# A change to a kernel

A Trainium2 kernel in raw Bass. Each change is traced through the code before it is run; then its result is given, and at the end why.

## The inputs

From the reference program:

~~~python
kernel_name = 'mk_conv_preact_d2_conv_nhwc64_85dc10'
_drawn_inputs = setup_inputs
def setup_inputs(seed: int = 0):
    np.random.seed(seed)
    _w = jnp.asarray
    def _rec_inputs():
        import jax
        import jax.numpy as jnp
        _gk = jax.random.key(seed)
        x = -0.000125 + 0.9999 * jax.random.normal(jax.random.fold_in(_gk, 1), (8, 256, 256, 64), jnp.float32)
        return x
    x = _rec_inputs()
    def _L0_conv_setup():
        import jax, jax.numpy as jnp
        import numpy as np
        MODES = 16
        DIMS = 2
        WIDTH = 64
        key = jax.random.key(seed)
        k1, k2, k3, k4 = jax.random.split(key, 4)
        scale = 1.0 / (np.sqrt(2.0) * WIDTH * WIDTH)
        bound = np.sqrt(1.0 / WIDTH)
        x = jax.random.normal(k1, (8, 256, 256, WIDTH), dtype=jnp.float32)
        conv = scale * jax.random.normal(k2, (2, MODES, MODES, WIDTH, WIDTH), dtype=jnp.float32)
        skip_kernel = jax.random.uniform(k3, (WIDTH, WIDTH), minval=-bound, maxval=bound, dtype=jnp.float32)
        skip_bias = jax.random.uniform(k4, (WIDTH,), minval=-bound, maxval=bound, dtype=jnp.float32)
        return {'x': x, 'conv': conv, 'skip_kernel': skip_kernel, 'skip_bias': skip_bias}
    _L0_conv_all = _L0_conv_setup()
    _L0_conv_in = {k: v for k, v in _L0_conv_all.items() if k in ('conv', 'skip_kernel', 'skip_bias', )}
    del _L0_conv_all
    def _L1_conv_setup():
        import jax, jax.numpy as jnp
        import numpy as np
        def _complex_matmul_2d(a, w):
            wr, wi = (w[..., 0], w[..., 1])
            ar, ai = (jnp.real(a), jnp.imag(a))
            out_r = jnp.einsum('bixy,ioxy->boxy', ar, wr) - jnp.einsum('bixy,ioxy->boxy', ai, wi)
            out_i = jnp.einsum('bixy,ioxy->boxy', ai, wr) + jnp.einsum('bixy,ioxy->boxy', ar, wi)
            return out_r + 1j * out_i
        key = jax.random.key(seed)
        ks = jax.random.split(key, 5)
        B, M, N, C, NM = (16, 256, 256, 64, 32)
        x = jax.random.normal(ks[0], (B, M, N, C), dtype=jnp.float32)
        fw_scale = 1.0 / (C * C) ** 0.5 * 0.5
        fw1 = jax.random.normal(ks[1], (C, C, NM, NM, 2), dtype=jnp.float32) * fw_scale
        fw2 = jax.random.normal(ks[2], (C, C, NM, NM, 2), dtype=jnp.float32) * fw_scale
        W = jax.random.normal(ks[3], (C, C), dtype=jnp.float32) * (1.0 / C ** 0.5)
        b = jnp.zeros((C,), dtype=jnp.float32)
        return {'x': x, 'fw1': fw1, 'fw2': fw2, 'W': W, 'b': b}
    _L1_conv_all = _L1_conv_setup()
    _L1_conv_in = {k: v for k, v in _L1_conv_all.items() if k in ('fw1', 'fw2', 'W', 'b', )}
    del _L1_conv_all
    return {
        "x": x,
        "L0_conv_conv": _L0_conv_in["conv"],
        "L0_conv_skip_kernel": _L0_conv_in["skip_kernel"],
        "L0_conv_skip_bias": _L0_conv_in["skip_bias"],
        "L1_conv_fw1": _L1_conv_in["fw1"],
        "L1_conv_fw2": _L1_conv_in["fw2"],
        "L1_conv_W": _L1_conv_in["W"],
        "L1_conv_b": _L1_conv_in["b"],
    }
def setup_inputs(seed=0):
    import zlib
    import numpy as np
    out = dict(_drawn_inputs(seed))
    spreads = {'L1_conv_b': (0.0, 0.1)}
    factors = {'L0_conv_conv': 200.0, 'L1_conv_fw1': 200.0, 'L1_conv_fw2': 200.0, 'L1_conv_W': 200.0}
    for name, (base, spread) in spreads.items():
        noise = np.random.default_rng([zlib.crc32(name.encode()), seed]).standard_normal(out[name].shape)
        drawn = base * np.exp(spread * noise) if base else spread * noise
        out[name] = jnp.asarray(drawn.astype(out[name].dtype))
    for name, factor in factors.items():
        out[name] = (out[name] * factor).astype(out[name].dtype)
    return out
~~~

## The kernel

This version passes the check below. Parts that the changes do not touch are left out, as marked.

~~~python
from contextlib import ExitStack
import numpy as np
import concourse.bass as bass
from concourse import mybir
F32 = mybir.dt.float32
F16 = mybir.dt.float16
ALU = mybir.AluOpType
ACT = mybir.ActivationFunctionType
AX = mybir.AxisListType
N = 256
C = 64
P = 128
HALVES = N // P
K0 = 16
K1 = 32
EPS = 1e-5
CW = 16
QUADS = 4
ROW_W = 8
TURN_C = 4
COLUMN_K = 8
KC = 4
OH = C // 2
class Memory:
    def __init__(self, nc):
        self.nc, self.stack = nc, ExitStack()
    def sb(self, name, shape, dt=F32):
        return self.stack.enter_context(self.nc.sbuf_tensor(name, shape, dt))
    def ps(self, name, shape, dt=F32):
        return self.stack.enter_context(self.nc.psum_tensor(name, shape, dt))
    def sem(self, name):
        return self.stack.enter_context(self.nc.semaphore(name))
# ... lines 33 to 36 left out
def load_constants(nc, pairs):
    with Memory(nc) as m:
        landed = m.sem("constants_landed")
        with nc.Block() as block:
            @block.sync
            def _(sp):
# ... lines 43 to 56 stand in the diff
        column_ps = [m.ps(f"column_ps{i}", [P, COLUMN_K, C]) for i in range(2)]
        landed = [[m.sem(f"stage_landed{s}_{i}") for i in range(QUADS)] for s in range(2)]
# ... lines 59 to 65 left out
        turn_taken = [m.sem("turn_taken_act"), m.sem("turn_taken_dve")]
        columns_ready = m.sem("columns_ready")
# ... lines 68 to 80 stand in the diff
                image(2 * n + 1, 1, True, False)
                image(2 * n + 2, 0, True, False)
            image(B - 1, 1, True, True)
        @block.sync
        def _(sp):
            with sp.Fori(0, B) as b:
                for t in range(STEPS):
                    for i in range(QUADS):
                        hh, blk = divmod(i, 2)
                        sp.wait_ge(low, (b * STEPS + t) * QUADS + i + 1)
# ... lines 91 to 97 left out
        def _(act):
# ... lines 99 to 103 left out
            def take_rows(b, parity, t, lag):
# ... lines 105 to 108 left out
                nc.scalar.activation(rows[parity][:, :, j:j + ROW_W], row_ps[0][:, :, :].rearrange("p w c -> p c w"),
                                     ACT.Copy).then_inc(rows_taken[0], 1)
            def take_turn(b, s):
# ... lines 112 to 115 left out
                nc.scalar.activation(turned[:, :, c:c + TURN_C], turn_ps[0][:, :, :].rearrange("p c n -> p n c"),
                                     ACT.Copy).then_inc(turn_taken[0], 1)
            def take_columns(b):
# ... lines 119 to 135 stand in the diff
                    nb, nt = next_step(b, t)
# ... lines 137 to 146 left out
                    if lag and 2 * t + 1 < TURN_STEPS:
                        take_turn(b - 1, 2 * t + 1)
# ... lines 149 to 167 stand in the diff
            dve.sem_inc(gram_taken, 1)
            dve.sem_inc(modes_taken, 2)
            for i in range(2):
                dve.sem_inc(rows_taken[i], 1)
                dve.sem_inc(turn_taken[i], 1)
            dve.sem_inc(parts_used, 2)
            dve.sem_inc(columns_ready, 1)
            for i in range(2):
                dve.sem_inc(columns_taken[i], 1)
# ... lines 177 to 188 left out
            def take_turn(b, s):
# ... lines 190 to 193 left out
                nc.vector.tensor_copy(turned[:, :, c:c + TURN_C],
                                      turn_ps[1][:, :, :].rearrange("p c n -> p n c")).then_inc(turn_taken[1], 1)
# ... lines 196 to 199 left out
            def take_columns(b):
# ... lines 201 to 210 stand in the diff
                    ahead = not (last and t + 1 == STEPS)
# ... lines 212 to 223 left out
                    if lag and 2 * t + 1 < TURN_STEPS:
                        take_turn(b - 1, 2 * t + 1)
# ... lines 226 to 232 stand in the diff
            take_gram(B - 1)
# ... lines 234 to 240 stand in the diff
                pe.wait_ge(rows_taken[half], b * STEPS + t + 1)
# ... lines 242 to 310 left out
            pe.sem_inc(turn_ready, 2 * TURN_STEPS)
# ... lines 312 to 319 left out
def fw_slot(weights, f):
# ... lines 321 to 333 stand in the diff
        means = m.sb("means", [P, 2, B])
# ... lines 335 to 359 stand in the diff
        sums_ready = m.sem("sums_ready")
        means_ready = m.sem("means_ready")
# ... lines 362 to 373 stand in the diff
        U_ready = m.sem("U_ready")
        U_taken = m.sem("U_taken")
# ... lines 376 to 379 left out
        plane_taken = m.sem("plane_taken")
# ... lines 381 to 404 stand in the diff
                for r in range(2):
                    sp.dma_start(
# ... lines 407 to 412 stand in the diff
            for g in range(2):
                for first, row, plane in ((0, 0, g), (1, K0, g + 1)):
                    sp.wait_ge(plane_split, 2 * (plane + 1))
                    for part in range(2):
                        sp.dma_start(planes_d[:, :, part, g, row:row + K0 - first, :].rearrange("b y k c -> b y (k c)"),
# ... lines 418 to 458 stand in the diff
                    act.wait_ge(plane_ready, t + 1)
# ... lines 460 to 466 stand in the diff
            def step(ins):
# ... lines 468 to 487 stand in the diff
            for b in range(B):
                ins = nc.vector.tensor_tensor(scratch[:, b, :], products[:, b, :], w["eye_twice"][:, :], ALU.mult)
# ... lines 490 to 510 stand in the diff
            for d in range(2):
                rows = slice(d * C, (d + 1) * C)
                ins = nc.vector.scalar_tensor_tensor(out=mixed_in[rows, 0, d, :], in0=shift[rows, :], scalar=float(N),
# ... lines 514 to 527 stand in the diff
            for t in range(BANKS):
                for n in pieces_of(t):
                    dve.wait_ge(xm_high, n + 1)
                    v = xm_parts[n % 2]
# ... lines 532 to 564 stand in the diff
            step(nc.vector.tensor_tensor(flat(S_real), flat(S_real), flat(S_weighted), ALU.mult))
# ... lines 566 to 590 stand in the diff
            nc.tensor.matmul(ps_small[0:C, 64:64 + B], w["skip"][0:C, :], shift[0:C, :],
                             start=True, stop=True).then_inc(const_ready, 1)
            pe.wait_ge(A_ready, 1)
            for b in range(B):
                last = nc.tensor.matmul(ps_products[0:C, b * C:(b + 1) * C], products[0:C, b, :], A[0:C, b, :],
# ... lines 596 to 610 stand in the diff
                k = t * MB // MC
                if t * MB % MC == 0:
                    pe.wait_ge(weights_landed[k % 2], 32 * (k // 2 + 1))
# ... lines 614 to 621 stand in the diff
                    if j == MB - 1:
# ... lines 623 to 628 left out
            for b in range(B):
                last = nc.tensor.matmul(ps_small[0:C, 128 + b:129 + b], scratch[0:C, b, :], w["ones"][0:C, 0:1],
                                        start=True, stop=True)
# ... lines 632 to 648 stand in the diff
COS_0, SIN_0 = ROWS_1, ROWS_1 + K0
ROWS = ROWS_1 + 2 * K0 - 1
# ... lines 651 to 657 left out
PARTS_IN = 8
def relay_part(copy, D, by_channel, n):
    part = slice(n * C // PARTS_IN, (n + 1) * C // PARTS_IN)
    v = by_channel[:, part, :]
    for dst, src in ((v[:, :, S1], D[:, SIN_1:ROWS_1, part]), (v[:, :, C1_AGAIN], D[:, COS_1 + 1:SIN_1, part]),
                     (v[:, :, C0], D[:, COS_0:SIN_0, part]), (v[:, :, S0], D[:, SIN_0:ROWS, part])):
        copy(dst, src.rearrange("p k c -> p c k"))
    copy(v[:, :, C1_FIRST], D[:, COS_1, part])
# ... lines 666 to 672 stand in the diff
    PASSES = C // OH
# ... lines 674 to 677 left out
    BANKS = 4
# ... lines 679 to 703 left out
    def flush_at(step):
        done = [number[k] + 1 for k in project_at(step)]
        return [blk for blk in range(K1 // FLUSH + 1) if rows_done(blk) in done]
# ... lines 707 to 713 stand in the diff
        out = [m.sb(f"project_out{i}", [P, 2, 2, 2, 2, FLUSH, C], F16) for i in range(2)]
# ... lines 715 to 718 left out
        ps = [m.ps(f"mix_ps{i}", [P, MG, 2, OH]) for i in range(BANKS)]
        ps_turn = [m.ps(f"mix_turn_ps{i}", [P, MG // 2, P]) for i in range(2)]
        ps_out = [m.ps(f"project_ps{i}", [P, 2, 2, 2, C]) for i in range(2)]
        landed = [m.sem(f"fw_landed{i}") for i in range(SL)]
# ... lines 723 to 740 left out
        def load(eng, f, n):
            chunk, part = divmod(n, PASSES)
            if n >= SL:
                eng.wait_ge(ready, (n - SL + 1) * KC)
            eng.dma_start(fw_slot(weights[n % SL], f), fw_chunk(fw[f], x_of(f, chunk * KC) * 2 * K1, part)
                          ).then_inc(landed[n % SL], 16)
        def row_pieces(blk, h):
            first, end = rows_of(blk)[0], rows_of(blk)[-1] + 1
# ... lines 749 to 752 left out
        def store(eng, blk, h, signal):
            eng.wait_ge(out_high, rows_done(blk))
            eng.wait_ge(out_low, rows_done(blk))
            rows, places = row_pieces(blk, h)
# ... lines 757 to 761 left out
        def stores_of(i):
# ... lines 763 to 771 stand in the diff
                if step % KC == KC - 1 and step // KC + SL < LOADS:
                    load(sp, 0, step // KC + SL)
            for i in range(2):
                sp.wait_ge(stored[i], stores_of(i))
        @block.gpsimd
        def _(pool):
            def place(slot):
                f = slot % KC % 2
                half = slice(f * C, (f + 1) * C)
# ... lines 781 to 790 left out
        def _(act):
            def take_turn(slot):
                for i in range(2):
                    act.wait_ge(turn_ready, 2 * slot + i + 1)
                    if i == 0:
                        before = slot - KC if slot % KC else slot - 2 * KC
                        if before >= 0:
                            act.wait_ge(out_ready, max(number[k] for k in range(K1 + 1) for f in terms(k)
                                                       if slot_of(f, k) == before) + 1)
                    y0 = i * MG // 2
                    nc.scalar.activation(
                        turned(slot)[:, :, :, :, :].rearrange("p f r b (j g) -> p (f r b) j g", g=MG)[:, :, :, y0:y0 + MG // 2],
                        ps_turn[i][:, :, :].rearrange("p g (j n) -> p n j g", j=4), ACT.Copy).then_inc(turn_taken, 1)
            def take_high(k):
# ... lines 805 to 808 left out
                act.wait_ge(out_ready, number[k] + 1)
# ... lines 810 to 817 stand in the diff
                for blk in flush_at(step):
# ... lines 819 to 827 left out
        def _(dve):
            def place(slot):
                f = 1 - slot % KC % 2
                src = slice((1 - f) * C, (2 - f) * C)
# ... lines 832 to 997 left out
            def load(b, ch):
                wq, hh = chunk_at(ch)
                sp.wait_ge(turn_ready, (b * CHUNKS + ch + 1) * UNITS)
                sp.dma_start(x_in[ch % X_SLOTS][:, :, :],
                             x[bass.ds(b, 1), hh * P:(hh + 1) * P, wq * W2:(wq + 1) * W2, :]
                             .rearrange("o h w c -> h (o w) c")).then_inc(x_landed[ch % X_SLOTS], 16)
# ... lines 1004 to 1223 left out
def dft_constants():
# ... lines 1225 to 1243 left out
    rows = parts(np.concatenate([np.cos(a), -np.sin(a[1:])], 0))
# ... lines 1245 to 1255 left out
    e[spread(4, K0 - 1)], e[spread(5, K0 - 1)] = low[1:K0], low[K0:]
# ... lines 1257 to 1274 stand in the diff
        apply = m.sb("apply", [P, B, 2, C, 2], F16)
        w = {name: m.sb(f"c_{name}", list(tables[name].shape), tables[name].dtype) for name in LAST_TABLES}
        early = m.stack.enter_context(ExitStack())
        first = early.enter_context(Memory(nc))
# ... lines 1279 to 1282 left out
        for name, shape in (("skip", [P, C]), ("skip_bias", [C, 1]), ("W", [P, C]), ("bias", [1, C])):
# ... lines 1284 to 1288 left out
        loads.append((w["bias"][:, :], bias.unsqueeze(0)))
# ... lines 1290 to 1301 stand in the diff
    import concourse.bacc as bacc
# ... lines 1303 to 1310 left out
        return nc.dram_tensor(name, a.shape, mybir.dt.from_np(a.dtype), kind=kind).ap()
# ... lines 1312 to 1316 left out
~~~

## The check

Each version is built for the chip and then run in the instruction-level simulator with its race detector on. The run must end, and the outputs must be finite and agree with the reference within bounds. A version can fail by a data race, a semaphore race, a deadlock, NaN or inf, wrong values, a read of memory that it has not written, or a refusal by the build. The simulator fills memory that was never written with NaN and refuses most reads of bytes that still belong to an earlier tile.

## Change 1, to the kernel above

~~~diff
--- before.py
+++ after.py
@@ -43,14 +43,13 @@
                 for dst, src in pairs:
                     sp.dma_start(dst, src).then_inc(landed, 16)
                 sp.wait_ge(landed, 16 * len(pairs))
-def pass_1(nc, B, x, modes_x, gram, rows_dft, cols_dft, eye):
+def pass_1(nc, B, x, modes, lent, gram, rows_dft, cols_dft, eye):
     with Memory(nc) as m:
         stage = [[m.sb(f"stage{s}_{i}", [P, CW, C]) for i in range(QUADS)] for s in range(2)]
         parts = [m.sb(f"parts{s}", [P, QUADS, CW, 2 * C], F16) for s in range(2)]
         rows = [m.sb(f"rows{i}", [P, C, P]) for i in range(2)]
         turned = m.sb("rows_turned", [P, P, C])
-        columns_out = [m.sb(f"columns_out{i}", [P, COLUMN_K, C]) for i in range(2)]
-        modes = m.sb("modes", [P, K1 // 2, 2 * K1])
+        columns_out = [lent[:, i * COLUMN_K * C:(i + 1) * COLUMN_K * C].rearrange("p (k c) -> p k c", c=C) for i in range(2)]
         row_ps = [m.ps(f"row_ps{i}", [P, ROW_W, C]) for i in range(2)]
         gram_ps = m.ps("gram_ps", [P, 512])
         turn_ps = [m.ps(f"turn_ps{i}", [P, TURN_C, P]) for i in range(2)]
@@ -68,13 +67,13 @@
         columns_taken = [m.sem("columns_taken_act"), m.sem("columns_taken_dve")]
         modes_ready = m.sem("modes_ready")
         modes_taken = m.sem("modes_taken")
-        modes_stored = m.sem("modes_stored")
         block = m.stack.enter_context(nc.Block())
         STEPS = P // CW
         HALF_STEPS = 2 * STEPS
         TURN_STEPS = C // (2 * TURN_C)
-        def modes_of(i):
-            return modes[:, :, :].rearrange("p (j i a) y -> p i a j y", i=2, a=COLUMN_K // 2)[:, i]
+        def modes_of(b, i, last):
+            image = modes[:, b:b + 1] if last else modes[:, bass.ds(b, 1), :, :, :]
+            return image.rearrange("p o (j i a) r y -> p i a (o j) (r y)", i=2, a=COLUMN_K // 2)[:, i]
         def images(eng, image):
             image(0, 0, False, False)
             with eng.Fori(0, (B - 2) // 2) as n:
@@ -119,17 +118,10 @@
                 act.wait_ge(columns_ready, 2 * b + 2)
                 nc.scalar.activation(columns_out[0][:, :, :], column_ps[0][:, :, :], ACT.Copy,
                                      scale=1 / 256).then_inc(columns_taken[0], 1)
-            def take_modes(b):
+            def take_modes(b, last):
                 act.wait_ge(modes_ready, 2 * b + 1)
-                act.wait_ge(modes_stored, 32 * b + 1)
-                nc.scalar.activation(modes_of(0), turn_ps[0][:, :, :].rearrange("p a (j y) -> p a j y", j=2),
+                nc.scalar.activation(modes_of(b, 0, last), turn_ps[0][:, :, :].rearrange("p a (j y) -> p a j y", j=2),
                                      ACT.Copy).then_inc(modes_taken, 1)
-            def store_modes(b, last):
-                act.wait_ge(modes_taken, 2 * b + 4)
-                for q in range(2):
-                    dst = modes_x[b:b + 1] if last else modes_x[bass.ds(b, 1), :, :, :, :]
-                    act.dma_start(dst.rearrange("o c (k q) r y -> q c (o k) (r y)", q=2)[q],
-                                  modes[q * C:(q + 1) * C, :, :]).then_inc(modes_stored, 16)
             def image(b, parity, lag, last):
                 for t in range(STEPS):
                     ahead = not (last and t + 1 == STEPS)
@@ -149,19 +141,14 @@
                     if lag and t == 5:
                         take_columns(b - 1)
                     if lag and t == 7:
-                        take_modes(b - 1)
-                if lag:
-                    store_modes(b - 1, False)
-            act.sem_inc(modes_stored, 1)
+                        take_modes(b - 1, False)
             for i in range(QUADS):
                 split(0, 0, i)
             images(act, image)
             for s in range(TURN_STEPS):
                 take_turn(B - 1, s)
             take_columns(B - 1)
-            take_modes(B - 1)
-            store_modes(B - 1, True)
-            act.wait_ge(modes_stored, 32 * B + 1)
+            take_modes(B - 1, True)
         @block.vector
         def _(dve):
             dve.sem_inc(low, 2 * QUADS)
@@ -201,10 +188,9 @@
                 dve.wait_ge(columns_ready, 2 * b + 3)
                 nc.vector.tensor_scalar(columns_out[1][:, :, :], column_ps[1][:, :, :], 1 / 256, None,
                                         ALU.mult).then_inc(columns_taken[1], 1)
-            def take_modes(b):
+            def take_modes(b, last):
                 dve.wait_ge(modes_ready, 2 * b + 2)
-                dve.wait_ge(modes_stored, 32 * b + 1)
-                nc.vector.tensor_copy(modes_of(1), turn_ps[1][:, :, :].rearrange("p a (j y) -> p a j y", j=2)
+                nc.vector.tensor_copy(modes_of(b, 1, last), turn_ps[1][:, :, :].rearrange("p a (j y) -> p a j y", j=2)
                                       ).then_inc(modes_taken, 1)
             def image(b, parity, lag, last):
                 for t in range(STEPS):
@@ -226,7 +212,7 @@
                     if lag and t == 6:
                         take_columns(b - 1)
                 if lag:
-                    take_modes(b - 1)
+                    take_modes(b - 1, False)
             for i in range(QUADS):
                 split(0, 0, i)
             images(dve, image)
@@ -234,7 +220,7 @@
             for s in range(TURN_STEPS):
                 take_turn(B - 1, s)
             take_columns(B - 1)
-            take_modes(B - 1)
+            take_modes(B - 1, True)
         @block.tensor
         def _(pe):
             def row_products(b, t, half):
@@ -321,13 +307,13 @@
     return weights[f * C:(f + 1) * C, :, :, :].rearrange("i o x y -> i o (x y)")
 def fw_chunk(fw, at, part):
     return fw.rearrange("i o x y r -> i o (x y r)")[:, part * OH:(part + 1) * OH, at:at + KC * 2 * K1]
-def norm_0(nc, B, gram, apply, modes_x, planes_d, x1, fw, fw_first, w):
+def norm_0(nc, B, gram, apply, planes_d, x1, fw, fw_first, fw_second, w):
     MODES = K0 * K0
     MC = 64
     MB = 32
     XB = 8
+    KH = K0 // 2
     with Memory(nc) as m:
-        xm = m.sb("x_modes", [P, B, K1, 2, K1])
         products = m.sb("products", [P, B, C])
         scratch = m.sb("scratch", [P, B, C])
         sums = m.sb("sums", [P, 2, B])
@@ -335,25 +321,26 @@
         var = m.sb("var", [P, B])
         std = m.sb("std", [P, B])
         rstd = m.sb("rstd", [P, B])
+        minus_rstd = m.sb("minus_rstd", [P, B])
         shift = m.sb("shift", [P, B])
         A = m.sb("A", [P, B, C])
+        both = m.sb("apply_both", [P, 2, B, 2, C], F16)
         const = m.sb("const", [C, B])
         mixed_in = m.sb("mixed_in", [P, MODES, 2, B])
         weights = [fw_first[:, :, :, :].rearrange("p o x y -> p (o x y)")[:, i * MC * C:(i + 1) * MC * C]
                    .rearrange("p (m o) -> p m o", o=C) for i in range(2)]
-        S = m.sb("S", [C, 2, K0, B, K0])
-        S_weighted, S_real = (x1[0:C, i * B // 2:(i + 1) * B // 2, :, :, :].rearrange("p b x r y -> p (b x r y)")
-                              .rearrange("p (r x b y) -> p r x b y", r=2, x=K0, b=B) for i in range(2))
-        cross_sum = m.sb("cross_sum", [C, B])
+        S = m.sb("S", [P, 2, KH, B, K0])
+        S_weighted = m.sb("S_weighted", [P, 2, KH, B, K0])
+        S_real = m.sb("S_real", [P, 2, KH, B, K0])
+        cross_sum = m.sb("cross_sum", [P, B])
         planes = [m.sb(f"planes{i}", [B * K0, XB, C]) for i in range(2)]
-        xm_parts = [m.sb(f"xm_parts{i}", [C, 2, 512], F16) for i in range(2)]
+        xm_parts = [m.sb(f"xm_parts{i}", [P, 2, 512], F16) for i in range(2)]
         plane_parts = m.sb("plane_parts", [B * K0, 3, 2, K0, C], F16)
         ps_products = m.ps("ps_products", [P, 512])
         ps_small = m.ps("ps_small", [P, 512])
-        ps_mix = [m.ps(f"ps_mix{i}", [P, 512]) for i in range(2)]
+        ps_mix = [m.ps(f"ps_mix{i}", [P, K0, 2, B]) for i in range(2)]
         ps_apply = [m.ps(f"ps_apply{i}", [P, 512]) for i in range(2)]
         ps_plane = [m.ps(f"ps_plane{i}", [P, XB, C]) for i in range(2)]
-        modes_landed = m.sem("modes_landed")
         fw_landed = m.sem("fw_first_landed")
         weights_landed = [m.sem(f"weights_landed{i}") for i in range(2)]
         products_ready = m.sem("products_ready")
@@ -362,12 +349,15 @@
         var_ready = m.sem("var_ready")
         std_ready = m.sem("std_ready")
         shift_ready = m.sem("shift_ready")
+        rstd_ready = m.sem("rstd_ready")
         const_ready = m.sem("const_ready")
         A_ready = m.sem("A_ready")
+        input_pool = m.sem("input_ready_pool")
         input_ready = m.sem("input_ready")
         mix_ready = m.sem("mix_ready")
         mix_taken = m.sem("mix_taken")
         S_ready = m.sem("S_ready")
+        both_ready = m.sem("apply_both_ready")
         apply_ready = m.sem("apply_ready")
         xm_high = m.sem("xm_high")
         xm_split = m.sem("xm_split")
@@ -381,24 +371,28 @@
         plane_split = m.sem("norm_plane_split")
         planes_stored = m.sem("layer_0_planes_stored")
         zeroed = m.sem("apply_zeroed")
+        both_zeroed = m.sem("apply_both_zeroed")
         centered = m.sem("centered")
         x1_ready = [m.sem(f"x1_ready{i}") for i in range(2)]
         chain = m.sem("vector_chain")
         block = m.stack.enter_context(nc.Block())
         BANKS = MODES // MB
-        PIECES = 4 * B
+        PIECES = 2 * B
         def piece(t):
-            b, q = divmod(t, 4)
-            return xm[0:C, b, :, :, :].rearrange("c x r y -> c (x r y)")[:, q * 512:(q + 1) * 512]
+            b, q = divmod(t, 2)
+            return x1[:, b, :, :, :].rearrange("p x r y -> p (x r y)")[:, q * 512:(q + 1) * 512]
         def pieces_of(bank):
             return range(bank * PIECES // BANKS, (bank + 1) * PIECES // BANKS)
         def plane_slots(t):
-            plane, q = divmod(t, K0 // XB)
-            return [plane_parts[:, plane, part, q * XB:(q + 1) * XB, :] for part in range(2)]
+            plane, q = divmod(t, 2)
+            return [plane_parts[:, plane, part, q::2, :] for part in range(2)]
+        def input_modes(d, r, q):
+            dst = mixed_in[d * C:(d + 1) * C, :, r, :].rearrange("p (k q y) b -> p q k y b", q=2, y=K0)[:, q]
+            src = x1[q * C:(q + 1) * C, :, 0:KH, r if d == 0 else 1 - r, 0:K0].rearrange("p b k y -> p k y b")
+            scale = (minus_rstd if (d, r) == (1, 0) else rstd)[q * C:(q + 1) * C, :]
+            return dst, src, scale
         @block.sync
         def _(sp):
-            for b in range(B):
-                sp.dma_start(xm[0:C, b, :, :, :], modes_x[b]).then_inc(modes_landed, 16)
             for k in range(MODES // MC):
                 if k >= 2:
                     sp.wait_ge(mix_ready, (k - 1) * MC // MB)
@@ -407,6 +401,8 @@
                         weights[k % 2][r * C:(r + 1) * C, :, :],
                         w["conv"][r].rearrange("x y i o -> i (x y) o")[:, k * MC:(k + 1) * MC, :],
                     ).then_inc(weights_landed[k % 2], 16)
+            for f in range(2):
+                sp.dma_start(fw_slot(fw_second, f), fw_chunk(fw[f], f * (K1 - KC) * 2 * K1, 1)).then_inc(fw_landed, 16)
             sp.wait_ge(mix_ready, BANKS)
             for f in range(2):
                 sp.dma_start(fw_slot(fw_first, f), fw_chunk(fw[f], f * (K1 - KC) * 2 * K1, 0)).then_inc(fw_landed, 16)
@@ -418,41 +414,52 @@
                                      plane_parts[:, plane, part, first:, :].rearrange("p k c -> p (k c)"),
                                      ).then_inc(planes_stored, 16)
             for i in range(2):
-                sp.wait_ge(x1_ready[i], B)
+                sp.wait_ge(x1_ready[i], B // 2)
             sp.wait_ge(planes_stored, 16 * 8)
-            sp.wait_ge(fw_landed, 32)
+            sp.wait_ge(fw_landed, 64)
         @block.gpsimd
         def _(pool):
+            for d, other in ((0, 1), (1, 0)):
+                nc.gpsimd.memset(both[d * C:(d + 1) * C, :, :, other, :], 0.0).then_inc(both_zeroed, 1)
             for d, other in ((slice(0, C), 1), (slice(C, P), 0)):
                 nc.gpsimd.memset(apply[d, :, :, :, other], 0.0).then_inc(zeroed, 1)
+            pool.wait_ge(rstd_ready, 1)
+            for q in range(2):
+                dst, src, scale = input_modes(1, 1, q)
+                for k in range(KH):
+                    nc.gpsimd.tensor_tensor(dst[:, k], src[:, k], scale.unsqueeze(1).to_broadcast([C, K0, B]),
+                                            ALU.mult).then_inc(input_pool, 1)
             pool.wait_ge(zeroed, 2)
+            pool.wait_ge(both_ready, 4)
+            for d in range(2):
+                half = slice(d * C, (d + 1) * C)
+                for part in range(2):
+                    nc.gpsimd.tensor_copy(apply[half, :, part, :, d], both[half, part, :, d, :]).then_inc(apply_ready, 1)
+            pool.wait_ge(apply_ready, 4)
             for t in range(6):
                 pool.wait_ge(plane_taken, 2 * (t + 1))
                 high, low = plane_slots(t)
                 nc.gpsimd.tensor_tensor(low, planes[t % 2][:, :, :], high, ALU.subtract).then_inc(plane_split, 1)
         @block.scalar
         def _(act):
-            for b in range(B):
-                act.dma_start(xm[C:, b, 0:K0, :, :], modes_x[b, :, 0:K0]).then_inc(modes_landed, 16)
             for n in range(2):
                 act.wait_ge(var_ready, n + 1)
-                nc.scalar.activation(std[0:P >> n, :], var[0:P >> n, :], ACT.Sqrt).then_inc(std_ready, 1)
+                nc.scalar.activation(std[:, :], var[:, :], ACT.Sqrt).then_inc(std_ready, 1)
                 if n == 1:
                     act.wait_ge(centered, 1)
                     for b in range(1, B, 2):
-                        for odd in range(2):
-                            nc.scalar.activation(x1[odd * C:(odd + 1) * C, b, :, :, :].rearrange("p x r y -> p x (r y)"),
-                                                 xm[0:C, b, odd::2, :, :].rearrange("p x r y -> p x (r y)"), ACT.Copy,
-                                                 scale=rstd[0:C, b:b + 1]).then_inc(x1_ready[1], 1)
+                        v = x1[:, b, :, :, :].rearrange("p x r y -> p (x r y)")
+                        nc.scalar.activation(v, v, ACT.Copy, scale=rstd[:, b:b + 1]).then_inc(x1_ready[1], 1)
                     break
                 def high(t):
                     nc.scalar.activation(xm_parts[t % 2][:, 0, :], piece(t), ACT.Copy, scale=1 / 16).then_inc(xm_high, 1)
                 high(0)
                 high(1)
                 act.wait_ge(input_ready, 1)
+                act.wait_ge(input_pool, K0)
                 for t in range(PIECES):
                     act.wait_ge(U_ready, t + 1)
-                    nc.scalar.activation(piece(t), ps_apply[t % 2][0:C, :], ACT.Copy).then_inc(U_taken, 1)
+                    nc.scalar.activation(piece(t), ps_apply[t % 2][:, :], ACT.Copy).then_inc(U_taken, 1)
                     if t + 2 < PIECES:
                         high(t + 2)
                 for t in range(6):
@@ -460,7 +467,8 @@
                     if t >= 2:
                         act.wait_ge(plane_split, t - 1)
                     for dst in (plane_slots(t)[0], planes[t % 2][:, :, :]):
-                        nc.scalar.activation(dst, ps_plane[t % 2][0:B * K0, :, :], ACT.Copy).then_inc(plane_taken, 1)
+                        nc.scalar.activation(dst, ps_plane[t % 2][0:B * K0, :, :], ACT.Copy,
+                                             scale=-1.0 if t >= 4 else 1.0).then_inc(plane_taken, 1)
         @block.vector
         def _(dve):
             count = [0]
@@ -468,20 +476,21 @@
                 count[0] += 1
                 ins.then_inc(chain, 1)
                 dve.wait_ge(chain, count[0])
-            def norm(n, rows):
+            def norm(n):
                 dve.wait_ge(means_ready, n + 1)
-                step(nc.vector.tensor_copy(means[0:rows, :, :].rearrange("p s b -> p (s b)"), ps_small[0:rows, 0:2 * B]))
-                step(nc.vector.tensor_tensor(var[0:rows, :], means[0:rows, 0, :], means[0:rows, 0, :], ALU.mult))
-                step(nc.vector.tensor_tensor(var[0:rows, :], means[0:rows, 1, :], var[0:rows, :], ALU.subtract))
-                nc.vector.tensor_scalar(var[0:rows, :], var[0:rows, :], 0.0, EPS, ALU.max, ALU.add).then_inc(var_ready, 1)
+                step(nc.vector.tensor_copy(means[:, :, :].rearrange("p s b -> p (s b)"), ps_small[:, 0:2 * B]))
+                step(nc.vector.tensor_tensor(var[:, :], means[:, 0, :], means[:, 0, :], ALU.mult))
+                step(nc.vector.tensor_tensor(var[:, :], means[:, 1, :], var[:, :], ALU.subtract))
+                nc.vector.tensor_scalar(var[:, :], var[:, :], 0.0, EPS, ALU.max, ALU.add).then_inc(var_ready, 1)
                 dve.wait_ge(std_ready, n + 1)
-                step(nc.vector.reciprocal(rstd[0:rows, :], std[0:rows, :]))
-                step(nc.vector.tensor_tensor(std[0:rows, :], rstd[0:rows, :], rstd[0:rows, :], ALU.mult))
-                step(nc.vector.tensor_tensor(std[0:rows, :], std[0:rows, :], var[0:rows, :], ALU.mult))
-                step(nc.vector.tensor_scalar(std[0:rows, :], std[0:rows, :], -0.5, 1.5, ALU.mult, ALU.add))
-                step(nc.vector.tensor_tensor(rstd[0:rows, :], rstd[0:rows, :], std[0:rows, :], ALU.mult))
-                nc.vector.scalar_tensor_tensor(out=shift[0:rows, :], in0=means[0:rows, 0, :], scalar=-1.0,
-                                               in1=rstd[0:rows, :], op0=ALU.mult, op1=ALU.mult).then_inc(shift_ready, 1)
+                step(nc.vector.reciprocal(rstd[:, :], std[:, :]))
+                step(nc.vector.tensor_tensor(std[:, :], rstd[:, :], rstd[:, :], ALU.mult))
+                step(nc.vector.tensor_tensor(std[:, :], std[:, :], var[:, :], ALU.mult))
+                step(nc.vector.tensor_scalar(std[:, :], std[:, :], -0.5, 1.5, ALU.mult, ALU.add))
+                step(nc.vector.tensor_tensor(rstd[:, :], rstd[:, :], std[:, :], ALU.mult))
+                dve.sem_inc(rstd_ready, 1)
+                nc.vector.scalar_tensor_tensor(out=shift[:, :], in0=means[:, 0, :], scalar=-1.0,
+                                               in1=rstd[:, :], op0=ALU.mult, op1=ALU.mult).then_inc(shift_ready, 1)
                 dve.wait_ge(shift_ready, n + 1)
             dve.wait_ge(products_ready, 1)
             step(nc.vector.tensor_copy(products[:, :, :].rearrange("p b c -> p (b c)"), ps_products[:, 0:B * C]))
@@ -490,21 +499,34 @@
             step(ins)
             step(nc.vector.tensor_reduce(sums[:, 1, :], scratch[:, :, :], AX.X, ALU.add))
             step(nc.vector.tensor_scalar(sums[:, 1, :], sums[:, 1, :], 1 / N / N, None, ALU.mult))
-            dve.wait_ge(modes_landed, 32 * B)
-            nc.vector.tensor_scalar(sums[:, 0, :], xm[:, :, 0, 0, 0], 1 / N, None, ALU.mult).then_inc(sums_ready, 1)
-            norm(0, P)
+            for d in range(2):
+                nc.vector.tensor_scalar(sums[d * C:(d + 1) * C, 0, :], x1[0:C, :, 0, 0, 0], 1 / N, None,
+                                        ALU.mult).then_inc(sums_ready, 1)
+            norm(0)
+            step(nc.vector.tensor_scalar(minus_rstd[:, :], rstd[:, :], -1.0, None, ALU.mult))
             for b in range(B):
                 ins = nc.vector.scalar_tensor_tensor(out=A[:, b, :], in0=w["skip"][:, :], scalar=rstd[:, b:b + 1],
                                                      in1=w["eye_twice"][:, :], op0=ALU.mult, op1=ALU.add)
             ins.then_inc(A_ready, 1)
-            for b in range(B):
-                for d in range(2):
-                    rows = slice(d * C, (d + 1) * C)
-                    for r in range(2):
-                        src = xm[rows, b, 0:K0, r if d == 0 else 1 - r, 0:K0]
-                        dst = mixed_in[rows, :, r, b].rearrange("p (x y) -> p x y", x=K0)
-                        nc.vector.tensor_scalar(dst, src, rstd[rows, b:b + 1], -1.0 if (d, r) == (1, 0) else 1.0,
-                                                ALU.mult, ALU.mult)
+            dve.wait_ge(A_ready, 1)
+            dve.wait_ge(both_zeroed, 2)
+            halves = [slice(0, C), slice(C, P)]
+            for d, half in enumerate(halves):
+                ins = nc.vector.tensor_scalar(both[half, 0, :, d, :], A[half, :, :], 16.0, None, ALU.mult)
+                ins.then_inc(both_ready, 1)
+            dve.wait_ge(both_ready, 2)
+            for d, half in enumerate(halves):
+                nc.vector.scalar_tensor_tensor(out=both[half, 1, :, d, :], in0=A[half, :, :], scalar=16.0,
+                                               in1=both[half, 0, :, d, :], op0=ALU.mult,
+                                               op1=ALU.subtract).then_inc(both_ready, 1)
+            for d, r in ((0, 0), (0, 1), (1, 0)):
+                for q in range(2):
+                    dst, src, scale = input_modes(d, r, q)
+                    for k in range(KH):
+                        ins = nc.vector.tensor_tensor(dst[:, k], src[:, k], scale.unsqueeze(1).to_broadcast([C, K0, B]),
+                                                      ALU.mult)
+            step(ins)
+            dve.wait_ge(input_pool, K0)
             dve.wait_ge(const_ready, 1)
             step(nc.vector.tensor_scalar(const[:, :], ps_small[0:C, 64:64 + B], w["skip_bias"][:, 0:1], float(N),
                                          ALU.add, ALU.mult))
@@ -514,14 +536,6 @@
                                                      in1=mixed_in[rows, 0, d, :], op0=ALU.mult, op1=ALU.add)
                 step(ins)
             dve.sem_inc(input_ready, 1)
-            halves = [slice(0, C), slice(C, P)]
-            for j, d in enumerate(halves):
-                ins = nc.vector.tensor_scalar(apply[d, :, 0, :, j], A[d, :, :], 16.0, None, ALU.mult)
-            step(ins)
-            for j, d in enumerate(halves):
-                nc.vector.scalar_tensor_tensor(out=apply[d, :, 1, :, j], in0=A[d, :, :], scalar=16.0,
-                                               in1=apply[d, :, 0, :, j], op0=ALU.mult,
-                                               op1=ALU.subtract).then_inc(apply_ready, 1)
             dve.wait_ge(GA_ready, 1)
             nc.vector.tensor_tensor(scratch[0:C, :, :].rearrange("p b c -> p (b c)"), ps_products[0:C, 0:B * C],
                                     A[0:C, :, :].rearrange("p b c -> p (b c)"), ALU.mult).then_inc(AGA_ready, 1)
@@ -532,33 +546,29 @@
                     nc.vector.scalar_tensor_tensor(out=v[:, 1, :], in0=piece(n), scalar=1 / 16, in1=v[:, 0, :],
                                                    op0=ALU.mult, op1=ALU.subtract).then_inc(xm_split, 1)
                 dve.wait_ge(mix_ready, t + 1)
-                for odd in range(2):
-                    v = ps_mix[t % 2][odd * C:(odd + 1) * C, 0:MB * B].rearrange("p (k r b) -> p k r b", r=2, b=B)
-                    for r in range(2):
-                        for x0 in range(MB // K0):
-                            modes = v[:, x0 * K0 // 2:(x0 + 1) * K0 // 2, r, :].rearrange("p k b -> p b k")
-                            nc.vector.tensor_copy(S[:, r, t * MB // K0 + x0, :, odd::2], modes)
-                            ins = nc.vector.tensor_scalar(S_weighted[:, r, t * MB // K0 + x0, :, odd::2], modes, 2.0, None,
-                                                          ALU.mult)
+                for r in range(2):
+                    modes = ps_mix[t % 2][:, :, r, :].rearrange("p y b -> p b y")
+                    nc.vector.tensor_copy(S[:, r, t, :, :], modes)
+                    ins = nc.vector.tensor_scalar(S_weighted[:, r, t, :, :], modes, 2.0, None, ALU.mult)
                 ins.then_inc(mix_taken, 1)
             dve.wait_ge(mix_taken, BANKS)
-            step(nc.vector.tensor_tensor(S[:, 0, 0, :, 0], S[:, 0, 0, :, 0], const[:, :], ALU.add))
+            step(nc.vector.tensor_tensor(S[0:C, 0, 0, :, 0], S[0:C, 0, 0, :, 0], const[:, :], ALU.add))
             dve.sem_inc(S_ready, 1)
             def flat(t):
                 return t[:, :, :, :, :].rearrange("p r x b y -> p (r x b y)")
             step(nc.vector.tensor_copy(S_weighted[:, :, :, :, 0], S[:, :, :, :, 0]))
             step(nc.vector.tensor_scalar(flat(S_real), flat(S_weighted), 0.5, None, ALU.mult))
-            nc.vector.tensor_copy(S_real[:, 0, 0, :, 0], S[:, 0, 0, :, 0])
-            step(nc.vector.memset(S_real[:, 1, 0, :, 0], 0.0))
-            dve.wait_ge(U_taken, 4 * B)
+            nc.vector.tensor_copy(S_real[0:C, 0, 0, :, 0], S[0:C, 0, 0, :, 0])
+            step(nc.vector.memset(S_real[0:C, 1, 0, :, 0], 0.0))
+            dve.wait_ge(U_taken, PIECES)
             for b in range(B):
                 for r in range(2):
-                    ins = nc.vector.tensor_tensor(xm[0:C, b, 0:K0, r, 0:K0], xm[0:C, b, 0:K0, r, 0:K0],
+                    ins = nc.vector.tensor_tensor(x1[:, b, 0:KH, r, 0:K0], x1[:, b, 0:KH, r, 0:K0],
                                                   S_real[:, r, :, b, :], ALU.add)
             step(ins)
             for b in range(B):
                 for r in range(2):
-                    ins = nc.vector.scalar_tensor_tensor(out=S_real[:, r, :, b, :], in0=xm[0:C, b, 0:K0, r, 0:K0],
+                    ins = nc.vector.scalar_tensor_tensor(out=S_real[:, r, :, b, :], in0=x1[:, b, 0:KH, r, 0:K0],
                                                          scalar=2.0, in1=S_real[:, r, :, b, :], op0=ALU.mult,
                                                          op1=ALU.subtract)
             step(ins)
@@ -566,25 +576,25 @@
             step(nc.vector.tensor_reduce(cross_sum[:, :], S_real[:, :, :, :, :].rearrange("p r x b y -> p b (r x) y"),
                                          AX.XY, ALU.add))
             dve.wait_ge(square_ready, 1)
-            step(nc.vector.tensor_tensor(cross_sum[:, :], cross_sum[:, :], ps_small[0:C, 128:128 + B], ALU.add))
-            nc.vector.tensor_scalar(sums[0:C, 0, :], xm[0:C, :, 0, 0, 0], 1 / N, None, ALU.mult).then_inc(sums_ready, 1)
-            nc.vector.tensor_scalar(sums[0:C, 1, :], cross_sum[:, :], 1 / N / N, None, ALU.mult).then_inc(sums_ready, 1)
-            norm(1, C)
-            nc.vector.scalar_tensor_tensor(out=xm[0:C, :, 0, 0, 0], in0=means[0:C, 0, :], scalar=float(-N),
-                                           in1=xm[0:C, :, 0, 0, 0], op0=ALU.mult, op1=ALU.add).then_inc(centered, 1)
+            step(nc.vector.tensor_tensor(cross_sum[0:C, :], cross_sum[0:C, :], ps_small[0:C, 128:128 + B], ALU.add))
+            for d in range(2):
+                nc.vector.tensor_scalar(sums[d * C:(d + 1) * C, 0, :], x1[0:C, :, 0, 0, 0], 1 / N, None,
+                                        ALU.mult).then_inc(sums_ready, 1)
+            nc.vector.tensor_scalar(sums[:, 1, :], cross_sum[:, :], 2 / N / N, None, ALU.mult).then_inc(sums_ready, 1)
+            norm(1)
+            nc.vector.scalar_tensor_tensor(out=x1[0:C, :, 0, 0, 0], in0=means[0:C, 0, :], scalar=float(-N),
+                                           in1=x1[0:C, :, 0, 0, 0], op0=ALU.mult, op1=ALU.add).then_inc(centered, 1)
             dve.wait_ge(centered, 1)
             for b in range(0, B, 2):
-                for odd in range(2):
-                    nc.vector.tensor_scalar(x1[odd * C:(odd + 1) * C, b, :, :, :].rearrange("p x r y -> p x (r y)"),
-                                            xm[0:C, b, odd::2, :, :].rearrange("p x r y -> p x (r y)"), rstd[0:C, b:b + 1],
-                                            None, ALU.mult).then_inc(x1_ready[0], 1)
+                v = x1[:, b, :, :, :].rearrange("p x r y -> p (x r y)")
+                nc.vector.tensor_scalar(v, v, rstd[:, b:b + 1], None, ALU.mult).then_inc(x1_ready[0], 1)
         @block.tensor
         def _(pe):
             for p in range(2):
                 last = nc.tensor.matmul(ps_products[:, 0:B * C].rearrange("p (b c) -> p b c", c=C), w["sum_parts"][:, p, :],
                                         gram[:, :, p * C:(p + 1) * C], start=(p == 0), stop=(p == 1))
             last.then_inc(products_ready, 1)
-            pe.wait_ge(sums_ready, 1)
+            pe.wait_ge(sums_ready, 2)
             nc.tensor.matmul(ps_small[:, 0:2 * B], w["pair_mean"][:, :], sums[:, :, :].rearrange("p s b -> p (s b)"),
                              start=True, stop=True).then_inc(means_ready, 1)
             pe.wait_ge(shift_ready, 1)
@@ -596,15 +606,15 @@
                                         start=True, stop=True)
             last.then_inc(GA_ready, 1)
             def apply_to_modes(t):
-                b = t // 4
+                b = t // 2
                 if t == 0:
-                    pe.wait_ge(apply_ready, 2)
+                    pe.wait_ge(both_ready, 4)
                 if t >= 2:
                     pe.wait_ge(U_taken, t - 1)
                 pe.wait_ge(xm_split, t + 1)
                 for n, (p, q) in enumerate(((0, 0), (0, 1), (1, 0))):
-                    last = nc.tensor.matmul(ps_apply[t % 2][0:C, :], apply[0:C, b, q, :, 0], xm_parts[t % 2][:, p, :],
-                                            start=(n == 0), stop=(n == 2))
+                    last = nc.tensor.matmul(ps_apply[t % 2][:, :], both[:, q, b, :, :].rearrange("p j o -> p (j o)"),
+                                            xm_parts[t % 2][:, p, :], start=(n == 0), stop=(n == 2))
                 last.then_inc(U_ready, 1)
             pe.wait_ge(input_ready, 1)
             for t in range(BANKS):
@@ -614,8 +624,9 @@
                 if t >= 2:
                     pe.wait_ge(mix_taken, t - 1)
                 for j in range(MB):
-                    mode = t * MB + j
-                    last = nc.tensor.matmul(ps_mix[t % 2][j % 2 * C:(j % 2 + 1) * C, j // 2 * 2 * B:(j // 2 + 1) * 2 * B],
+                    y, odd = divmod(j, 2)
+                    mode = t * MB + odd * K0 + y
+                    last = nc.tensor.matmul(ps_mix[t % 2][odd * C:(odd + 1) * C, y, :, :],
                                             weights[k % 2][:, mode % MC, :],
                                             mixed_in[:, mode, :, :].rearrange("p r b -> p (r b)"),
                                             start=True, stop=True)
@@ -632,17 +643,18 @@
             last.then_inc(square_ready, 1)
             pe.wait_ge(S_ready, 1)
             for t in range(6):
-                plane, q = divmod(t, K0 // XB)
+                plane, q = divmod(t, 2)
                 if t >= 2:
                     pe.wait_ge(plane_taken, 2 * (t - 1))
-                r, eye = ((0, "eye"), (1, "eye"), (0, "minus_eye"))[plane]
+                r = (0, 1, 0)[plane]
                 for x in range(XB):
+                    half = slice(q * C, (q + 1) * C)
                     last = nc.tensor.matmul(ps_plane[t % 2][0:B * K0, x, :],
-                                            S[:, r, q * XB + x, :, :].rearrange("c b y -> c (b y)"), w[eye][0:C, 0:C],
+                                            S[half, r, x, :, :].rearrange("c b y -> c (b y)"), w["eye"][half, half],
                                             start=True, stop=True)
                 last.then_inc(plane_ready, 1)
-            pe.wait_ge(sums_ready, 3)
-            nc.tensor.matmul(ps_small[0:C, 0:2 * B], w["pair_mean"][0:C, 0:C], sums[0:C, :, :].rearrange("p s b -> p (s b)"),
+            pe.wait_ge(sums_ready, 5)
+            nc.tensor.matmul(ps_small[:, 0:2 * B], w["pair_mean"][:, :], sums[:, :, :].rearrange("p s b -> p (s b)"),
                              start=True, stop=True).then_inc(means_ready, 1)
 COS_1, SIN_1 = 0, K1 + 1
 ROWS_1 = 2 * K1 + 1
@@ -666,7 +678,7 @@
     return copy(v.rearrange("p c (a e) -> p c a e", e=8)[:, :, :, 4:6],
                 D[:, COS_1 + 1:SIN_1, part].rearrange("p (a e) c -> p c a e", e=2))
 PROJECT_SCALE = 1.0 / (N * float(np.sqrt(np.float32(N * (N // 2 + 1)))))
-def mix_project(nc, B, x1, fw, fw_first, planes_1, w):
+def mix_project(nc, B, x1, fw, weights, planes_1, w):
     SL = 2
     MG = K1 // 4
     R = 2 * 2 * B
@@ -707,7 +719,6 @@
     def rows_done(blk):
         return max(number[k] for k in rows_of(blk)) + 1
     with Memory(nc) as m:
-        weights = [fw_first] + [m.sb(f"fw{i}", [P, OH, KC, 2 * K1]) for i in range(1, SL)]
         blocks = [m.sb(f"blocks{i}", [P, 2, 2, B, K1]) for i in range(KC)]
         mixed = [m.sb(f"mixed{i}", [P, MG, 2, C]) for i in range(KC)]
         T = [m.sb(f"mix_turned{i}", [P, 2, 2, B, K1]) for i in range(KC + 1)]
@@ -763,9 +774,8 @@
             return 64 * len([blk for blk in range(K1 // FLUSH + 1) if blk % 2 == i])
         @block.sync
         def _(sp):
-            sp.sem_inc(landed[0], 32)
-            for n in range(1, SL):
-                load(sp, 0, n)
+            for n in range(SL):
+                sp.sem_inc(landed[n], 32)
             for step in range(STEPS + 8):
                 for blk in flush_at(step):
                     store(sp, blk, 0, stored)
@@ -810,8 +820,6 @@
                 nc.scalar.activation(out[blk % 2][:, 0, :, :, :, at, :].rearrange("p n g h c -> p (n g h) c"),
                                      ps_out[number[k] % 2][:, :, :, :, :].rearrange("p n g h c -> p (n g h) c"), ACT.Copy,
                                      scale=PROJECT_SCALE).then_inc(out_high, 1)
-            for n in range(1, SL):
-                load(act, 1, n)
             for step in range(STEPS + 8):
                 for k in project_at(step):
                     take_high(k)
@@ -1257,18 +1265,17 @@
     t["waves_h0"] = e
     eye = np.eye(P, dtype=np.float32)
     t["eye"] = eye
-    t["minus_eye"] = -eye[:C, :C]
     t["eye_twice"] = np.concatenate([eye[:C, :C]] * 2, 0)
     t["ones"] = np.ones((P, 1), np.float32)
     c = np.arange(P)
     same = (c[:, None] % C == c[None, :] % C)
     t["sum_parts"] = np.stack([same, 2 * same], 1).astype(np.float32)
-    t["pair_mean"] = (((c[:, None] // 2) == (c[None, :] % C) // 2) * 0.5).astype(np.float32)
+    t["pair_mean"] = (((c[:, None] % C // 2) == (c[None, :] % C) // 2) * 0.25).astype(np.float32)
     return t
 def two_fourier_layers(nc, x, conv, skip_kernel, skip_bias, fw1, fw2, W, bias, y, tables):
     B = x.shape[0]
     scratch = {}
-    for name, shape, dt in (("modes_x", (B, C, K1, 2, K1), F32), ("planes_0", (B, K0, 2, 2, ROWS - ROWS_1, C), F16),
+    for name, shape, dt in (("planes_0", (B, K0, 2, 2, ROWS - ROWS_1, C), F16),
                             ("planes_1", (2, P, 2, 2, ROWS_1, C), F16)):
         scratch[name] = nc.dram_tensor(name, shape, dt, kind="Internal").ap()
     with Memory(nc) as m:
@@ -1290,12 +1297,13 @@
         w["conv"] = conv
         load_constants(nc, loads)
         gram = first.sb("gram", [P, B, 2 * C])
-        pass_1(nc, B, x, scratch["modes_x"], gram, w["rows_dft"], w["cols_dft"], w["eye"])
+        x1 = first.sb("x1", [P, B, K1 // 2, 2, K1])
+        lent = apply[:, :, :, :, :].rearrange("p b q c w -> p (b q c w)").bitcast(F32)
+        pass_1(nc, B, x, x1, lent, gram, w["rows_dft"], w["cols_dft"], w["eye"])
         with Memory(nc) as mm:
-            x1 = mm.sb("x1", [P, B, K1 // 2, 2, K1])
-            fw_first = mm.sb("fw_first", [P, OH, KC, 2 * K1])
-            norm_0(nc, B, gram, apply, scratch["modes_x"], scratch["planes_0"], x1, (fw1, fw2), fw_first, w)
-            mix_project(nc, B, x1, (fw1, fw2), fw_first, scratch["planes_1"], w)
+            weights = [mm.sb(f"fw{i}", [P, OH, KC, 2 * K1]) for i in range(2)]
+            norm_0(nc, B, gram, apply, scratch["planes_0"], x1, (fw1, fw2), *weights, w)
+            mix_project(nc, B, x1, (fw1, fw2), weights, scratch["planes_1"], w)
         early.close()
         pass_2(nc, B, x, y, apply, scratch["planes_0"], scratch["planes_1"], w)
 def kernel(x, L0_conv_conv, L0_conv_skip_kernel, L0_conv_skip_bias, L1_conv_fw1, L1_conv_fw2, L1_conv_W, L1_conv_b):
~~~

### Trace

1. The hunks, in order.
- `pass_1`: `modes` becomes the persistent `x1` `[P, B, 16, 2, 32]`; `columns_out` becomes two views of `lent` (bytes of `apply`); `modes_stored` and `store_modes` go.
- `norm_0` memory: `xm` goes; new `minus_rstd`, `both`, `S`, `S_weighted`, `S_real` on 128 partitions; new semaphores `rstd_ready`, `input_pool`, `both_ready`, `both_zeroed`.
- Sync: loads `fw_second`; final counts change.
- GpSimd: zeroes `both`, writes `mixed_in` for (d, r) = (1, 1), copies `both` into `apply`.
- Scalar: full-partition `piece`, in-place scaling of `x1`, scale -1 for planes.
- Vector: `norm` on all partitions, `both`, `input_modes`, new `S` layout.
- Tensor: waits, block-diagonal `both`, mode order, `ps_plane` from both partition halves.
- `mix_project`: weights passed in; tables; driver.

2. `pass_1`. Is `lent` large enough? With B = 8, `apply` holds 8·2·64·2 = 2048 fp16, so 1024 fp32; the views end at 2·8·64 = 1024, an exact fit. `modes_of` splits 16 = j·2·4, so j = 2, shape `[p, 4, 2, 64]`, and `turn_ps` gives `[p, 4, 2, 64]`. The removed `modes_stored` waits in `take_modes` guarded reuse of one `modes` buffer; each image now has its own slice of `x1`. The removed `act.wait_ge(modes_taken, 2 * b + 4)` only guarded the store. The block's end, which orders `x1` and `lent` against `norm_0`, is not printed.

3. Layout. The old store mapped `modes[q*C:(q+1)*C]` to x = 2k + q. So `x1` partition half q, row k holds x = 2k + q, the same layout the old final scaling wrote with `odd::2`. `input_modes` splits the mode index as `(k q y)` = k·32 + q·16 + y = (2k+q)·16 + y, which agrees.

4. Weights loads. `fw_second` gets part 1 of chunk 0; the old `load(…, 1)` has `divmod(1, 2)` = (0, 1), the same part. `fw_landed`: four DMAs, 64, and the only printed wait is the full 64. `landed[1]` is preset to 32, the value two loads gave before.

5. `sums_ready`. Two increments, PE waits 2; then two more and one, PE waits 5. All come from DVE and both waits are full counts, since the later three follow `means_ready`. `pair_mean` now averages four rows at 0.25: for `sums[:, 0]`, duplicated in both halves, that gives the pair mean. For the second `sums[:, 1]`, the halves hold partial sums, and 0.25·2 = 0.5 of the total, as before.

6. `rstd_ready`. `dve.sem_inc(rstd_ready, 1)` follows the `chain` wait of the last `rstd` step. Pool waits 1; the second increment needs `means_ready` 2, far behind `input_pool`. For (1, 1) Pool uses `rstd`, not `minus_rstd`, so its operand is written by then. Does DVE overwrite `rstd` or `x1` under Pool? `dve.wait_ge(input_pool, K0)` (2·8 = 16 increments) precedes `norm(1)`, and ACT has the same wait before writing `piece(t)`.

7. Operand legality in `input_modes`. `src` and `scale` both start at partition q·C, so the two SBUF inputs agree. The output starts at d·C, for example Pool with q = 0 reads 0–63 and writes 64–127. The Trainium skill does not say whether a GpSimd elementwise output may start on other partitions than its inputs; this stays an open build risk. Shapes: `dst[:, k]`, `src[:, k]` and the broadcast are all `[64, 16, 8]`.

8. `both`. Pool zeroes `both[0:C, …, 1]` and `both[C:, …, 0]`; DVE writes `[half d, …, d]` after `A_ready` and `both_zeroed` 2. `both_ready` goes 1, 2, self-wait, 3, 4; PE and Pool wait 4. Every element is written. `lhsT` is `[128, 128]` block-diagonal, fp16 like `xm_parts`. Pool's copies into `apply` fill column d, the memset fills the other, and `apply_ready` 4 is awaited.

9. Pieces. PIECES = 16, 1024 elements per image, two of 512; `pieces_of` gives 2 per bank. ACT writes `piece(t)` after `U_ready` t+1, which follows `xm_split` t+1, the DVE read. DVE's `input_modes` reads end at `step(ins)` before `input_ready`. `high(t + 2)` follows the `U_ready` wait, so PE has finished with that `xm_parts` slot. `x1_ready`: four increments each, wait B // 2 = 4.

10. Mixing. Mode = t·32 + odd·16 + y: x = 2t + odd, stored at half `odd`, `S[:, r, t]`, KH = 8 = BANKS. `ps_mix` is 256 fp32 per partition, 1 KiB, half a bank. Do both tiles share a bank while PE writes one and DVE reads the other? That depends on the allocator's alignment, which is not printed. If packed, `ps_mix[0]` and `ps_mix[1]` would collide, since PE bank t = 1 waits nothing on `mix_taken`. Before the change each was `[P, 512]`, a full bank. The Trainium skill, "PSUM — Partial Sum Buffer", states that two engines on the same bank and quadrant collide even at disjoint columns. With `ps_products` and `ps_small` filling banks 0 and 1, a bump allocation puts the tiles at bytes 4096 and 5120, both in bank 2. DVE reads `ps_mix[0]` after `mix_ready` 1 while PE writes `ps_mix[1]` on the same partitions. Possible conflict, conditional on padding.

11. Planes. `ps_plane[t % 2]` with q = t % 2: even t uses rows 0–63 into tile 0, odd t rows 64–127 into tile 1, so different row tiles use different banks. `plane_parts[…, q::2, :]` places x = 2k + q. The -1 scale covers t = 4, 5, plane 2.

12. DVE neighbours. In the bank loop `tensor_copy(S…)` carries no increment, but the last `tensor_scalar` does and DVE's queue is strict FIFO. In the `S_real` pair the copy and memset write different elements, then `step`. Before `sums[…, 0, :]` is rewritten, PE's read finished at `means_ready` 1. `minus_rstd` is stepped. `both_ready` 3 and 4 read part 0 after the wait for 2. The shift update of `mixed_in[C:, 0, 1, :]`, Pool's element, follows `input_pool`. `cross_sum` is reduced on all 128 partitions before its read.

13. Space. `pass_1` drops 4 KiB + 4 KiB and gains 32 KiB of `x1`: stage 32, parts 32, rows 64, turned 32, gram 4, `x1` 32, `apply` 4 give 200 KiB plus tables whose sizes are left out; the total cannot be formed. The lending of `apply` marks it as tight against about 208. `norm_0` loses 64 KiB of `xm` and gains 32 + 16 + 8.

14. Weighing. No fault is certain on the printed lines. The open points, in order of meeting: SBUF room in `pass_1` and Pool's shifted output at build, then the half-bank `ps_mix` pair, which rests on unprinted allocation. The riskiest new data access, Pool's read of `x1` and write of `mixed_in`, is closed by the two `wait_ge(input_pool, K0)` lines. The forecast is a pass, with a PSUM bank conflict as the leading alternative.

Verdict before the run: it passes the check (chance of passing: 57 in 100).

### Result

The version passed the check. It also gave the right result on a Trainium2 chip.

## Why change 1 passed

A near version failed with a data race:

~~~text
PsumBankConflict: PSUM bank conflict (core 0): PE WRITE(ps_plane0) and the earlier PE WRITE(ps_plane0) both use PSUM bank 6, partitions 0-31, and nothing orders them: the earlier instruction is PE instruction #6661 and engine PE is only synchronized with PE instructions through #6649. PSUM collision: two Tensor Engine matmuls from different row tiles (stationary operands at SBUF partitions 0 and 64, tiling mode 64x128) write the same PSUM bank quadrant (partitions 0-127 and 0-127) without ordering. The PE array runs different row tiles of one tiling mode concurrently; on trn2 this is NRT error 1004 (PSUM_COLLISION) at 4 or more fp32 columns per matmul and silently wrong sums at 1-2 columns.
[cut]
~~~

From that version to this one:

~~~diff
--- before.py
+++ after.py
@@ -385,6 +385,6 @@
             return range(bank * PIECES // BANKS, (bank + 1) * PIECES // BANKS)
         def plane_slots(t):
-            plane, q = divmod(t, K0 // XB)
-            return [plane_parts[:, plane, part, q * XB:(q + 1) * XB, :] for part in range(2)]
+            plane, q = divmod(t, 2)
+            return [plane_parts[:, plane, part, q::2, :] for part in range(2)]
         def input_modes(d, r, q):
             dst = mixed_in[d * C:(d + 1) * C, :, r, :].rearrange("p (k q y) b -> p q k y b", q=2, y=K0)[:, q]
@@ -436,9 +436,9 @@
                 for part in range(2):
                     nc.gpsimd.tensor_copy(apply[half, :, part, :, d], both[half, part, :, d, :]).then_inc(apply_ready, 1)
+            pool.wait_ge(apply_ready, 4)
             for t in range(6):
                 pool.wait_ge(plane_taken, 2 * (t + 1))
                 high, low = plane_slots(t)
                 nc.gpsimd.tensor_tensor(low, planes[t % 2][:, :, :], high, ALU.subtract).then_inc(plane_split, 1)
-            pool.wait_ge(apply_ready, 4)
         @block.scalar
         def _(act):
@@ -644,13 +644,12 @@
             pe.wait_ge(S_ready, 1)
             for t in range(6):
-                plane, q = divmod(t, K0 // XB)
+                plane, q = divmod(t, 2)
                 if t >= 2:
                     pe.wait_ge(plane_taken, 2 * (t - 1))
                 r = (0, 1, 0)[plane]
                 for x in range(XB):
-                    k, odd = divmod(q * XB + x, 2)
-                    half = slice(odd * C, (odd + 1) * C)
+                    half = slice(q * C, (q + 1) * C)
                     last = nc.tensor.matmul(ps_plane[t % 2][0:B * K0, x, :],
-                                            S[half, r, k, :, :].rearrange("c b y -> c (b y)"), w["eye"][half, half],
+                                            S[half, r, x, :, :].rearrange("c b y -> c (b y)"), w["eye"][half, half],
                                             start=True, stop=True)
                 last.then_inc(plane_ready, 1)
~~~

The change spreads `S` over both partition halves, so the `ps_plane` matmuls now take their stationary operand from partition 0 or from partition 64, two different row tiles. The Trainium skill, "PSUM — Partial Sum Buffer", states that different row tiles may not access one bank at the same time and that software must keep them apart.

The near version chose the half per matmul, `k, odd = divmod(q * XB + x, 2)`: x = 0 used partition 0 and x = 1 partition 64, both into `ps_plane[t % 2]` with no wait between them. The message reports this: two PE writes to `ps_plane0`, bank 6, stationary operands at partitions 0 and 64. The pair is likely two neighbouring x of one trip.

This version has `plane, q = divmod(t, 2)` and `half = slice(q * C, (q + 1) * C)`, so q = t % 2. All matmuls into `ps_plane[0]` use partitions 0–63 and all into `ps_plane[1]` use 64–127. Each tile is 8·64 = 512 fp32, one full bank. `plane_parts[:, plane, part, q::2, :]` restores the order x = 2k + q. The kernel before the change had no such hazard: `S` lay on `C` partitions, with `w[eye][0:C, 0:C]`.

The trace in hindsight. Step 11 decided it: each `ps_plane` tile gets one row tile. Step 13 miscounts `norm_0`: beside 32 KiB for `fw_second` and 16 KiB for `S_weighted` and `S_real`, `both` adds 2·8·2·64 = 2048 fp16, 4 KiB and not 8, while `S` shrinks from 16 KiB to 8 KiB. Steps 2 and 13 rested on left-out lines, step 2 also on an assumed B = 8 taken from the input shape, and step 10 on a guessed packing at bytes 4096 and 5120. The build accepted the `pass_1` SBUF total and the GpSimd output that starts on other partitions than its inputs, and the chip run gave the right result with it. No conflict was reported for the 1 KiB `ps_mix` tiles; their placement is not printed, but the message puts `ps_plane0`, the seventh PSUM tile of `norm_0`, in bank 6, which fits one bank per tile and not the packing that step 10 guessed.

To carry over. When a change moves a matmul's stationary operand onto a second partition half, list for each PSUM tile the start partitions of the matmuls that write it: different row tiles of one tiling mode that would write the same bank quadrant need different banks, or a wait or an explicit drain between them.
